# Attention-gate path reworked: load order, engine of the gate-row copies, and issue order on ScalarE, VectorE and TensorE

A Trainium2 kernel in raw Bass, reviewed for correctness before it was run.

## The reference

~~~python
import numpy as np
import jax
import jax.numpy as jnp
def _softmax(x, axis=-1):
    return jax.nn.softmax(x, axis=axis)
def _gelu(x):
    return jax.nn.gelu(x, approximate=True)
def _silu(x):
    return jax.nn.silu(x)
def _sigmoid(x):
    return jax.nn.sigmoid(x)
def _layernorm(x, axis=-1, eps=1e-05):
    m = jnp.mean(x, axis=axis, keepdims=True)
    v = jnp.var(x, axis=axis, keepdims=True)
    return (x - m) / jnp.sqrt(v + eps)
def _scatter_add(tgt, idx, src, axis=0):
    return tgt.at[idx].add(src)
def _segment_sum(src, seg, n):
    return jax.ops.segment_sum(src, seg, n)
kernel_name = 'mk_adaln_d1_jaxref_r8_2db6c0'
def setup_inputs(seed: int=0):
    np.random.seed(seed)
    _w = jnp.asarray
    def _L0_attn_setup():
        import jax, jax.numpy as jnp
        import numpy as np
        BH = 32
        BW = 32
        key = jax.random.key(seed)
        k1, k2, k3, k4 = jax.random.split(key, 4)
        B, S, K, N = (2, 256, 512, 512)
        data = jax.random.normal(k1, (B, S, K), dtype=jnp.float32)
        weight = jax.random.normal(k2, (N, K), dtype=jnp.float32) * 0.02
        bias = jax.random.normal(k3, (N,), dtype=jnp.float32) * 0.02
        Nb, Kb = (N // BH, K // BW)
        block_on = jax.random.uniform(k4, (Nb, Kb)) < 0.3
        mask = jnp.repeat(jnp.repeat(block_on, BH, axis=0), BW, axis=1).astype(jnp.int32)
        return {'data': data, 'mask': mask, 'weight': weight, 'bias': bias}
    _L0_attn_in = _L0_attn_setup()
    def _L0_ffn_setup():
        import jax, jax.numpy as jnp
        import numpy as np
        DIM = 512
        HID = 1376
        R = 16
        SCALING = 32.0 / 16.0
        def _lora_linear(x, w, a, b):
            base = jnp.einsum('bsd,od->bso', x, w)
            low = jnp.einsum('bsr,or->bso', jnp.einsum('bsd,rd->bsr', x, a), b)
            return base + low * SCALING
        key = jax.random.key(seed)
        ks = jax.random.split(key, 10)
        s_in = 1.0 / np.sqrt(DIM)
        s_hid = 1.0 / np.sqrt(HID)
        return {'x': jax.random.normal(ks[0], (4, 256, DIM), jnp.float32), 'w1': jax.random.normal(ks[1], (HID, DIM), jnp.float32) * s_in, 'w3': jax.random.normal(ks[2], (HID, DIM), jnp.float32) * s_in, 'w2': jax.random.normal(ks[3], (DIM, HID), jnp.float32) * s_hid, 'lora_A1': jax.random.normal(ks[4], (R, DIM), jnp.float32) * s_in, 'lora_B1': jax.random.normal(ks[5], (HID, R), jnp.float32) * 0.02, 'lora_A3': jax.random.normal(ks[6], (R, DIM), jnp.float32) * s_in, 'lora_B3': jax.random.normal(ks[7], (HID, R), jnp.float32) * 0.02, 'lora_A2': jax.random.normal(ks[8], (R, HID), jnp.float32) * s_hid, 'lora_B2': jax.random.normal(ks[9], (DIM, R), jnp.float32) * 0.02}
    _L0_ffn_in = _L0_ffn_setup()
    _L0_c = _w((lambda *s: np.random.randn(*s).astype(np.float32) * 0.05)(2, 512))
    _L0_wmod = _w((lambda *s: np.random.randn(*s).astype(np.float32) * 0.05)(512, 6 * 512) * 512 ** (-0.5))
    _d = {'L0_attn_data': _L0_attn_in['data'], 'L0_attn_mask': _L0_attn_in['mask'], 'L0_attn_weight': _L0_attn_in['weight'], 'L0_attn_bias': _L0_attn_in['bias'], 'L0_ffn_w1': _L0_ffn_in['w1'], 'L0_ffn_w3': _L0_ffn_in['w3'], 'L0_ffn_w2': _L0_ffn_in['w2'], 'L0_ffn_lora_A1': _L0_ffn_in['lora_A1'], 'L0_ffn_lora_B1': _L0_ffn_in['lora_B1'], 'L0_ffn_lora_A3': _L0_ffn_in['lora_A3'], 'L0_ffn_lora_B3': _L0_ffn_in['lora_B3'], 'L0_ffn_lora_A2': _L0_ffn_in['lora_A2'], 'L0_ffn_lora_B2': _L0_ffn_in['lora_B2'], 'L0_c': _L0_c, 'L0_wmod': _L0_wmod}
    _x0 = _d['L0_attn_data']
    _d['L0_attn_data'] = jax.random.normal(jax.random.fold_in(jax.random.key(seed), 1), (2, 512, 512), dtype=_x0.dtype)
    del _x0
    return _d
def reference(L0_attn_data, L0_attn_mask, L0_attn_weight, L0_attn_bias, L0_ffn_w1, L0_ffn_w3, L0_ffn_w2, L0_ffn_lora_A1, L0_ffn_lora_B1, L0_ffn_lora_A3, L0_ffn_lora_B3, L0_ffn_lora_A2, L0_ffn_lora_B2, L0_c, L0_wmod):
    def _L0_attn_ref(data, mask, weight, bias):
        import jax, jax.numpy as jnp
        import numpy as np
        BH = 32
        BW = 32
        N, K = weight.shape
        Nb, Kb = (N // BH, K // BW)
        bm = mask.reshape(Nb, BH, Kb, BW).sum(axis=(1, 3)) > 0
        wb = weight.reshape(Nb, BH, Kb, BW) * bm[:, None, :, None].astype(weight.dtype)
        w = wb.reshape(N, K)
        out = jnp.einsum('bsk,nk->bsn', data, w) + bias
        return out
    def _L0_ffn_ref(x, w1, w3, w2, lora_A1, lora_B1, lora_A3, lora_B3, lora_A2, lora_B2):
        import jax, jax.numpy as jnp
        import numpy as np
        DIM = 512
        HID = 1376
        R = 16
        SCALING = 32.0 / 16.0
        def _lora_linear(x, w, a, b):
            base = jnp.einsum('bsd,od->bso', x, w)
            low = jnp.einsum('bsr,or->bso', jnp.einsum('bsd,rd->bsr', x, a), b)
            return base + low * SCALING
        h1 = _lora_linear(x, w1, lora_A1, lora_B1)
        h3 = _lora_linear(x, w3, lora_A3, lora_B3)
        g = jax.nn.silu(h1) * h3
        return _lora_linear(g, w2, lora_A2, lora_B2)
    x = L0_attn_data
    mod = (_silu(L0_c) @ L0_wmod).reshape(L0_c.shape[0], 6, 1, -1)
    sa, ca, ga, sb, cb, gb = (mod[:, 0], mod[:, 1], mod[:, 2], mod[:, 3], mod[:, 4], mod[:, 5])
    ga = (2 * (ga >= 0) - 1) * jnp.maximum(jnp.abs(ga), 0.25)
    gb = (2 * (gb >= 0) - 1) * jnp.maximum(jnp.abs(gb), 0.25)
    h = _layernorm(x, axis=-1) * (1 + ca) + sa
    x = x + ga * _L0_attn_ref(h, L0_attn_mask, L0_attn_weight, L0_attn_bias)
    h = _layernorm(x, axis=-1) * (1 + cb) + sb
    x = x + gb * _L0_ffn_ref(h, L0_ffn_w1, L0_ffn_w3, L0_ffn_w2, L0_ffn_lora_A1, L0_ffn_lora_B1, L0_ffn_lora_A3, L0_ffn_lora_B3, L0_ffn_lora_A2, L0_ffn_lora_B2)
    return x
_drawn_inputs = setup_inputs
def setup_inputs(seed=0):
    import zlib
    import numpy as np
    out = dict(_drawn_inputs(seed))
    spreads = {}
    factors = {'L0_attn_bias': 8.0}
    for name, (base, spread) in spreads.items():
        noise = np.random.default_rng([zlib.crc32(name.encode()), seed]).standard_normal(out[name].shape)
        drawn = base * np.exp(spread * noise) if base else spread * noise
        out[name] = jnp.asarray(drawn.astype(out[name].dtype))
    for name, factor in factors.items():
        out[name] = (out[name] * factor).astype(out[name].dtype)
    return out
~~~

## The kernel before

This version passed the check below.

Parts that the change does not touch are left out, as marked.

~~~python
from contextlib import ExitStack
import numpy as np
import concourse.bass as bass
from concourse import mybir
P = 128
ALU = mybir.AluOpType
ACT = mybir.ActivationFunctionType
AX = mybir.AxisListType
F32 = mybir.dt.float32
F32R = mybir.dt.float32r
I32 = mybir.dt.int32
B, S, D, HID, R = 2, 512, 512, 1376, 16
BLOCK = 32
SCALING = 32.0 / 16.0
EPS = 1e-05
GATE_MIN = 0.25
KT = D // P
T = S // P
TILES = B * T
NORMS = 2 * TILES
HT = -(-HID // P)
WIDTH = [min(P, HID - j * P) for j in range(HT)]
NB = D // BLOCK
HALF = D // 2
SLOTS = 4
EARLY_TILES = 2
WARM_MATMULS = 28
RANKS = 4 * R
QUAD = 32
SHIFT_A, SCALE_A, GATE_A, SHIFT_F, SCALE_F, GATE_F = range(6)
# ... lines 31 to 34 left out
LORA_COLS = LORA_A2 + A2_COLS
LORA_FIRST, LORA_EARLY = 2, 4
LORA_CUTS = [(LORA_B13, LORA_B13 + 3 * P), (LORA_A13, LORA_A2), (LORA_A2, LORA_A2 + P), (LORA_B2, LORA_B13),
             (LORA_B13 + 3 * P, LORA_A13), (LORA_A2 + P, LORA_COLS)]
LORA_A = (1, 2, 5)
BLOCK_ONES, KEEP_B, KEEP_A = 0, P, P + 1
HALF_ON = P + 2
KEEP_BIAS = P + 4
IDENT = P + 6
MOD_C = IDENT + P
CONST_COLS = MOD_C + B * KT
PASSES = [(0, 0), (1, 0), (0, 1), (1, 1)]
CHUNKS = 12
LOW_DVE = (8, 9, 10, 11)
WHOLE_DVE = (4, 5, 6, 7, 9, 11)
X1_POOL = (4, 5, 6, 7)
TURN_BANKS = (1, 0, 2, 3)
GATE_COPIES = T
CENTRED = {0: 2, 1: 2, 4: 4, 5: 4, 6: 6, 8: 8, 9: 8, 10: 10}
NORMS_ACT = (2, 5, 8)
NORMS_DVE = (2, 3, 4)
X2_POOL = (0, 1, 2)
STEP_TURN = {3: 0, 4: 1, 5: 2, 6: 3}
MERGES = [("merge", r) for r in range(3 * HT)]
FIRST_MERGES = 2
FILL_H = 2
# ... lines 61 to 67 left out
SIDE_JOBS = side_jobs()
SIDE = {job: n for n, job in enumerate(SIDE_JOBS)}
def build(nc, x, mask, weight, bias, ffn, lora, wmod, consts, out):
# ... lines 71 to 73 left out
    with ExitStack() as ctx:
        def sb(name, shape, dt=F32, at=ctx):
            return at.enter_context(nc.sbuf_tensor(name, shape, dt))
        def sem(name):
            return ctx.enter_context(nc.semaphore(name))
# ... lines 79 to 106 left out
        with ExitStack() as early:
            mask_sb = sb("mask_sb", [P, KT, D], I32, at=early)
            wa = sb("wa", [P, KT, D], at=early)
            mask_part = sb("mask_part", [P, KT * NB], at=early)
# ... lines 111 to 128 left out
        gated_sum = [work[:, 1], work[:, 2]]
        gate_row_a = [mask_sb[:, b].bitcast(F32) for b in range(B)]
        acc = [ctx.enter_context(nc.psum_tensor(f"acc{t}", [P, D], F32)) for t in range(T)]
        up_a = ctx.enter_context(nc.psum_tensor("up_a", [P, S], F32))
        up_b = ctx.enter_context(nc.psum_tensor("up_b", [P, S], F32))
        side = [ctx.enter_context(nc.psum_tensor(f"side{n}", [P, 512], F32)) for n in range(2)]
# ... lines 135 to 139 left out
        wmod_a_loaded = [sem(f"wmod_a_loaded{f}") for f in range(2)]
        wmod_ga_loaded = sem("wmod_ga_loaded")
        wmod_f_loaded = sem("wmod_f_loaded")
        wmod_gf_loaded = sem("wmod_gf_loaded")
# ... lines 144 to 156 left out
        mask_out = sem("mask_out")
        block_on_ready = sem("block_on_ready")
        wa_masked = sem("wa_masked")
        wa_high_ready = sem("wa_high_ready")
# ... lines 161 to 168 left out
        gates_ready = sem("gates_ready")
        spread_out = sem("spread_out")
        gate_row_ready = sem("gate_row_ready")
        gate_row_loaded = [sem(f"gate_row_loaded{b}") for b in range(B)]
        stats_ready = sem("stats_ready")
# ... lines 174 to 212 left out
        def weight_parts(r):
            j, n = divmod(r, 3)
            if n < 2:
                half = slice(n * KT // 2, (n + 1) * KT // 2)
                src = raw[:, r % SLOTS, 0:KT * WIDTH[j]].rearrange("p (k m n) -> p k m n", k=KT // 2, m=2)
                return src, up_hi[j][:, half], up_lo[j][:, half]
            return raw[0:WIDTH[j], r % SLOTS], down_hi[j][0:WIDTH[j]], down_lo[j][0:WIDTH[j]]
        def lora_place(n):
# ... lines 221 to 223 left out
        def turn_bank(q):
            i, k = divmod(q, KT)
            return (acc[k], acc[TURN_BANKS[k]], (up_a, up_b, *side)[k])[i]
        def attn_bank(b, t):
            return acc[t] if b else front[t]
        def mask_bank(k):
            return acc[0] if k >= 2 else side[0]
        def mod_out_at(second, f):
            if second:
                return up_a[:, f * P:(f + 1) * P]
            return acc[0][:, 2 * P:3 * P] if f else up_b[:, 0:P]
        def cols_at(second, f):
            if second:
                return up_a[:, HALF + f * P:HALF + (f + 1) * P]
            return acc[0][:, 3 * P:4 * P] if f else up_a[:, 0:P]
        def mods_done(q):
            i, k = divmod(q, KT)
            return 3 if PASSES[i][1] else 1 + k // 2
        def merge_bank(r):
            return side[r] if r < FIRST_MERGES else side[SIDE[("merge", r)] % 2]
        def whole_place(q):
            return {2 * KT - 2: g, 2 * KT - 1: gate_row}[q][:] if q in (2 * KT - 2, 2 * KT - 1) else hbuf[:, q % 2]
        def low_done(q):
            by_dve = sum(n in LOW_DVE for n in range(q + 1))
            return (low_by_dve, by_dve) if q in LOW_DVE else (low_by_pool, q + 1 - by_dve)
        def h_done(q):
            by_dve = sum(n in WHOLE_DVE for n in range(q + 1))
            return (h_by_dve, by_dve) if q in WHOLE_DVE else (h_ready, q + 1 - by_dve)
        def x1_done(n):
            by_pool = sum(m in X1_POOL for m in range(n + 1))
            return (x1_by_pool, by_pool) if n in X1_POOL else (x1_by_dve, n + 1 - by_pool)
        def x2_done(n):
            by_pool = sum(m in X2_POOL for m in range(n + 1))
            return (x2_by_pool, by_pool) if n in X2_POOL else (x2_by_dve, n + 1 - by_pool)
        def gate_rows_out(n):
            return (acc[0][:, P:2 * P], front[1][:, 0:P])[n]
        block = ctx.enter_context(nc.Block())
        @block.sync
        def _(sp):
            def load_x(b):
                for t in range(T):
                    sp.dma_start(xt[:, b, t], x_rows[b, :, t]).then_inc(x_loaded[b][t], 16)
            def load_attention(k):
                sp.dma_start(mask_sb[:, k], mask[:, k]).then_inc(mask_loaded[k], 16)
                sp.dma_start(wa[:, k], weight[:, k]).then_inc(wa_loaded[k], 16)
            def load_lora(n):
                lo, hi = LORA_CUTS[n]
                sp.dma_start(lora_place(n), lora[:, lo:hi]).then_inc(lora_loaded[n], 16)
            def load_mod(lo, hi, loaded):
                sp.dma_start(wmod_sb[:, :, lo * D:hi * D], wmod_rows[:, :, lo * D:hi * D]).then_inc(loaded, 16)
            def load_first_mod(f):
                at = slice(f * D, (f + 1) * D)
                sp.dma_start(wmod_sb[:, :, at], wmod_rows[:, :, at]).then_inc(wmod_a_loaded[f], 16)
            load_x(0)
            sp.dma_start(mask_sb[:, 0], mask[:, 0]).then_inc(mask_loaded[0], 16)
            load_first_mod(0)
            sp.dma_start(wa[:, 0], weight[:, 0]).then_inc(wa_loaded[0], 16)
            load_attention(1)
            load_first_mod(1)
            load_attention(2)
            load_attention(3)
            load_x(1)
            load_mod(GATE_A, SHIFT_F, wmod_ga_loaded)
            for n in range(LORA_FIRST):
                load_lora(n)
            load_mod(SHIFT_F, GATE_F, wmod_f_loaded)
            for r in range(3 * HT):
                if r == 2:
                    load_mod(GATE_F, GATE_F + 1, wmod_gf_loaded)
                    for n in range(LORA_FIRST, len(LORA_CUTS)):
                        load_lora(n)
                if r >= SLOTS:
                    sp.wait_ge(w_ready, r - SLOTS + 1)
                sp.dma_start(raw[:, r % SLOTS], ffn[r]).then_inc(raw_loaded[r % SLOTS], 16)
            sp.wait_ge(gates_ready, 2)
            sp.wait_ge(*low_done(2 * KT - 1))
            sp.wait_ge(*low_done(CHUNKS + T - 1))
            for b in reversed(range(B)):
                for q in range(KT):
                    row = q * QUAD + b
                    sp.dma_start(gate_row_f[b][:, q * P:(q + 1) * P],
                                 gates_f[row:row + 1].unsqueeze(1).broadcast_to([1, P, P])
                                 ).then_inc(gate_row_loaded[b], 16)
            for n in range(TILES):
                sp.wait_ge(*x2_done(n))
                sp.dma_start(out_rows[n // T, :, n % T], xt[:, n // T, n % T]).then_inc(stored, 16)
            sp.wait_ge(stored, 16 * TILES)
        @block.gpsimd
        def _(pool):
            nc.gpsimd.memset(bias_raw[:], 0.0).then_inc(bias_cleared, 1)
            nc.gpsimd.memset(silu_c[:], 0.0).then_inc(silu_c_cleared, 1)
            nc.gpsimd.memset(exponent[:], -0.5).then_inc(exponent_ready, 1)
            nc.gpsimd.memset(f32(ones[:]), 1.0).then_inc(ones_ready, 1)
            def root(n, count):
                pool.wait_ge(moments_ready, n + count)
                at = slice(n, n + count)
                nc.gpsimd.tensor_scalar(rstd[:, at], moments[:, at, 1], EPS, None, ALU.add
                                        ).then_inc(variance_ready, count)
                pool.wait_ge(variance_ready, n + count)
                nc.gpsimd.tensor_tensor(rstd[:, at], rstd[:, at], exponent[:, 0:count], ALU.pow
                                        ).then_inc(rstd_ready, count)
            def low(q):
                i, k = divmod(q, KT)
                b, _ = PASSES[i]
                pool.wait_ge(high_ready, q + 1)
                if q < CHUNKS:
                    pool.wait_ge(*h_done(q))
                    src, tile = whole_place(q), (slice(None), k)
                else:
                    src = work[:, k].rearrange("p (k s) -> p k s", k=KT)
                    tile = (slice(None), slice(None), slice(k * P, (k + 1) * P))
                nc.gpsimd.tensor_tensor(ht_lo[b][tile], src, f32(ht_hi[b][tile]), ALU.subtract
                                        ).then_inc(low_by_pool, 1)
            def spread(j):
# ... lines 338 to 423 left out
        def _(act):
# ... lines 425 to 432 left out
            def bias_high():
                act.wait_ge(bias_loaded, 16 * (P // QUAD))
                nc.scalar.activation(bias_parts[:], bias_raw[:], ACT.Copy).then_inc(bias_high_ready, 1)
            def first_mod_evacuate(f):
                act.wait_ge(mod_out, 1 + f)
                nc.scalar.activation(mod_rows[:, 0, f * P:(f + 1) * P], mod_out_at(0, f), ACT.Copy
                                     ).then_inc(mod_rows_ready, 1)
            def mod_evacuate():
                act.wait_ge(mod_out, 3)
                nc.scalar.activation(mod_rows[:, 1], up_a[:, 0:HALF], ACT.Copy).then_inc(mod_rows_ready, 1)
            def norm(n):
                i, t = divmod(n, T)
# ... lines 445 to 454 left out
                i, k = divmod(q, KT)
                b, second = PASSES[i]
                act.wait_ge(turned, q + 1)
                if second:
                    act.wait_ge(attn_out, T * (b + 1))
                act.wait_ge(cols_ready, mods_done(q))
                bias_col, scale = columns_of(q)
                nc.scalar.activation(ht_hi[b][:, k], turn_bank(q)[:], ACT.Identity, bias=bias_col, scale=scale
                                     ).then_inc(high_ready, 1)
            def whole(q):
                act.wait_ge(high_ready, q + 1)
                if q >= 2:
                    act.wait_ge(*low_done(q - 2))
                bias_col, scale = columns_of(q)
                nc.scalar.activation(whole_place(q), turn_bank(q)[:], ACT.Identity, bias=bias_col, scale=scale
                                     ).then_inc(h_ready, 1)
            def modulate_tile(t):
                b, second = PASSES[3]
                act.wait_ge(turned, CHUNKS + t + 1)
                act.wait_ge(cols_ready, 3)
                src = side[SIDE[("turn", t)] % 2]
                for k in range(KT):
                    last = nc.scalar.activation(
                        work[:, t, k * P:(k + 1) * P], src[:, k * P:(k + 1) * P], ACT.Identity,
                        bias=shift[:, second, k, b:b + 1], scale=one_plus[:, second, k, b:b + 1])
                last.then_inc(h_ready, 1)
                act.wait_ge(*h_done(CHUNKS + t))
                act.wait_ge(attn_out, TILES)
                nc.scalar.activation(ht_hi[b][:, :, t * P:(t + 1) * P], work[:, t].rearrange("p (k s) -> p k s", k=KT),
                                     ACT.Copy).then_inc(high_ready, 1)
            def weight_high(r):
                act.wait_ge(merged, r + 1)
                src, dst, _ = weight_parts(r)
                nc.scalar.activation(dst, src, ACT.Copy).then_inc(w_high_ready, 1)
            def gated_high(j):
                w = WIDTH[j]
                act.wait_ge(h1_out, j + 3)
                act.wait_ge(down_weight_gated, j + 1)
                nc.scalar.activation(down_hi[j][0:w], gated_sum[j % 2][0:w], ACT.Copy).then_inc(gated_high_ready, 1)
            def gate_size(n):
                act.wait_ge(gate_out, n + 1)
                if n:
                    act.wait_ge(gates_ready, 1)
                nc.scalar.activation(gate_abs[:], gate_rows_out(n), ACT.Abs, scale=2.0
                                     ).then_inc(gate_abs_ready, 1)
            def gate_copy(q):
                act.wait_ge(spread_out, 1)
                act.wait_ge(block_on_ready, KT)
                src = acc[q][:, 2 * P:(2 + B) * P].rearrange("p (b n) -> p b n", b=B)
                nc.scalar.activation(mask_sb[:, 0:B, q * P:(q + 1) * P].bitcast(F32), src, ACT.Copy
                                     ).then_inc(gate_row_ready, 1)
            def lora_high(n):
                lo, hi = LORA_CUTS[n]
                act.wait_ge(lora_loaded[n], 16)
                nc.scalar.activation(parts[:, lo:hi], lora_place(n), ACT.Copy).then_inc(parts_high_ready, 1)
            def masked_weight_high(k):
                act.wait_ge(wa_masked, k + 1)
                nc.scalar.activation(wa_hi[k][:], wa[:, k], ACT.Copy).then_inc(wa_high_ready, 1)
            bias_high()
            norm(0)
            norm(1)
            first_mod_evacuate(0)
            masked_weight_high(0)
            high(0)
            whole(0)
            masked_weight_high(1)
            high(1)
            whole(1)
            first_mod_evacuate(1)
            masked_weight_high(2)
            high(2)
            whole(2)
            masked_weight_high(3)
            high(3)
            whole(3)
            norm(T)
            norm(T + 1)
            gate_size(0)
            norm(T + 2)
            lora_high(0)
            for q in TURN_BANKS:
                gate_copy(q)
            high(4)
            high(5)
            high(6)
            high(7)
            for n in range(1, len(LORA_CUTS)):
                lora_high(n)
            mod_evacuate()
            norm(2 * T)
            norm(2 * T + 1)
            gate_size(1)
            norm(2 * T + 2)
            weight_high(0)
            weight_high(1)
            high(8)
            high(9)
            whole(8)
            high(10)
            high(11)
            whole(10)
            weight_high(2)
            for s in range(B * HT):
                w = WIDTH[s % HT]
                more = s + 1 < HT
                act.wait_ge(h1_out, s + 1)
                if s:
                    act.wait_ge(g_low_ready, s)
                nc.scalar.activation(g[0:w], up_a[0:w], ACT.Silu).then_inc(silu_ready, 1)
                if more:
                    weight_high(3 * (s + 1))
                    weight_high(3 * (s + 1) + 1)
                if HT <= s < B * HT - 1:
                    gated_high(s - HT)
                act.wait_ge(g_ready, s + 1)
                nc.scalar.activation(g_hi[s % 2][0:w], g[0:w], ACT.Copy).then_inc(g_high_ready, 1)
                if more:
                    weight_high(3 * (s + 1) + 2)
                if s in STEP_TURN:
                    modulate_tile(STEP_TURN[s])
                if s == B * HT - 2:
                    gated_high(HT - 1)
        @block.vector
        def _(dve):
            nc.vector.memset(f32(ht_lo[1][:, 0]), 1.0).then_inc(warm_ready, 1)
            def moment(n):
                i, t = divmod(n, T)
# ... lines 582 to 613 left out
                b, second = PASSES[i]
                dve.wait_ge(high_ready, q + 1)
                dve.wait_ge(cols_ready, mods_done(q))
                if q not in (2 * KT - 2, 2 * KT - 1):
                    dve.wait_ge(*low_done(q - 2))
                nc.vector.tensor_scalar(whole_place(q), turn_bank(q)[:], one_plus[:, second, k, b:b + 1],
                                        shift[:, second, k, b:b + 1], ALU.mult, ALU.add).then_inc(h_by_dve, 1)
            def first_columns(f):
                dve.wait_ge(cols_out, 1 + f)
                src = cols_at(0, f).rearrange("p (v c b) -> p v c b", v=2, c=2)
                ks = slice(2 * f, 2 * f + 2)
                nc.vector.tensor_copy(shift[:, 0, ks], src[:, 0, :, 0:B])
                nc.vector.tensor_scalar(one_plus[:, 0, ks], src[:, 1, :, 0:B], 1.0, None, ALU.add
                                        ).then_inc(cols_ready, 1)
            def columns():
                dve.wait_ge(cols_out, 3)
                src = up_a[:, HALF:2 * HALF].rearrange("p (f v c b) -> p v f c b", f=2, v=2, c=2)
                nc.vector.tensor_copy(shift[:, 1].rearrange("p (f c) b -> p f c b", f=2), src[:, 0, :, :, 0:B])
                nc.vector.tensor_scalar(one_plus[:, 1].rearrange("p (f c) b -> p f c b", f=2),
                                        src[:, 1, :, :, 0:B], 1.0, None, ALU.add).then_inc(cols_ready, 1)
            def mask_sum(k):
                dve.wait_ge(mask_loaded[k], 16)
                nc.vector.tensor_reduce(mask_part[:, k * NB:(k + 1) * NB],
                                        mask_sb[:, k].rearrange("p (n c) -> p n c", c=BLOCK),
                                        AX.X, ALU.add).then_inc(mask_summed, 1)
            def mask_on(k):
                blocks = slice(k * NB, (k + 1) * NB)
                dve.wait_ge(mask_out, k + 1)
                nc.vector.tensor_scalar(block_on[:, blocks], mask_bank(k)[:, blocks], 0.0, None, ALU.is_gt
                                        ).then_inc(block_on_ready, 1)
            def mask_weight(k):
                blocks = slice(k * NB, (k + 1) * NB)
                dve.wait_ge(block_on_ready, k + 1)
                dve.wait_ge(wa_loaded[k], 16)
                tile = wa[:, k].rearrange("p (n c) -> p n c", c=BLOCK)
                nc.vector.tensor_tensor(tile, tile, block_on[:, blocks].unsqueeze(2).broadcast_to([P, NB, BLOCK]),
                                        ALU.mult).then_inc(wa_masked, 1)
            def gates_of(n):
                dst = (gates_a, gates_f)[n]
                dve.wait_ge(gate_abs_ready, n + 1)
                nc.vector.tensor_scalar(dst[:], gate_rows_out(n), 0.0, -0.5, ALU.is_ge, ALU.add
                                        ).then_inc(gate_sign_ready, 1)
                dve.wait_ge(gate_sign_ready, n + 1)
                nc.vector.scalar_tensor_tensor(dst[:], gate_abs[:], 2 * GATE_MIN, dst[:], ALU.max, ALU.mult
                                               ).then_inc(gates_ready, 1)
            def lora_part(n):
                lo, hi = LORA_CUTS[n]
                keep = KEEP_A if n in LORA_A else KEEP_B
                dve.wait_ge(parts_high_ready, n + 1)
                nc.vector.scalar_tensor_tensor(parts[:, lo:hi], f32(parts[:, lo:hi]), const[:, keep:keep + 1],
                                               lora_place(n), ALU.mult, ALU.add).then_inc(parts_ready, 1)
            def bias_part():
                dve.wait_ge(bias_high_ready, 1)
                nc.vector.scalar_tensor_tensor(bias_parts[:], f32(bias_parts[:]), const[:, KEEP_BIAS:KEEP_BIAS + 1],
                                               bias_raw[:], ALU.mult, ALU.add).then_inc(bias_ready, 1)
            def attn_gate(n):
                b, t = divmod(n, T)
                dve.wait_ge(attn_out, n + 1)
                dve.wait_ge(gate_row_ready, GATE_COPIES)
                if b:
                    dve.wait_ge(*x1_done(n - T))
                nc.vector.tensor_tensor(mid[n % T], attn_bank(b, t)[:], gate_row_a[b], ALU.mult).then_inc(attn_gated, 1)
            def add_x1(n):
                b, t = divmod(n, T)
                dve.wait_ge(attn_gated, n + 1)
                nc.vector.tensor_tensor(xt[:, b, t], mid[n % T], xt[:, b, t], ALU.add).then_inc(x1_by_dve, 1)
            def merge(r):
                src, _, _ = weight_parts(r)
                rows = WIDTH[r // 3] if r % 3 == 2 else P
                cols = D if r % 3 == 2 else KT * WIDTH[r // 3]
                dve.wait_ge(raw_loaded[r % SLOTS], 16 * (r // SLOTS + 1))
                dve.wait_ge(merge_out, r + 1)
                w = raw[0:rows, r % SLOTS, 0:cols]
                nc.vector.scalar_tensor_tensor(w, merge_bank(r)[0:rows, 0:cols], SCALING, w,
                                               ALU.mult, ALU.add).then_inc(merged, 1)
            def weight_low(r):
                src, high, low_part = weight_parts(r)
                dve.wait_ge(w_high_ready, r + 1)
                nc.vector.tensor_tensor(low_part, src, f32(high), ALU.subtract).then_inc(w_ready, 1)
            def down_end(n):
                b, t = divmod(n, T)
                dve.wait_ge(down_out, n + 1)
                if b:
                    nc.vector.tensor_tensor(xt[:, b, t], acc[t][:], xt[:, b, t], ALU.add).then_inc(x2_by_dve, 1)
                    return
                dve.wait_ge(gate_row_loaded[b], 16 * KT)
                nc.vector.tensor_tensor(raw[:, t], acc[t][:], gate_row_f[b][:], ALU.mult).then_inc(down_gated, 1)
                if n in X2_POOL:
                    return
                dve.wait_ge(down_gated, n + 1)
                nc.vector.tensor_tensor(xt[:, b, t], raw[:, t], xt[:, b, t], ALU.add).then_inc(x2_by_dve, 1)
            moment(0)
            moment(1)
            moment(2)
            centres(0)
            moment(3)
            dve.wait_ge(const_loaded, 16)
            nc.vector.tensor_copy(half_on[:], const[:, HALF_ON:HALF_ON + 2]).then_inc(half_on_ready, 1)
            bias_part()
            mask_sum(0)
            norm(2)
            norm(3)
            mask_on(0)
            mask_weight(0)
            first_columns(0)
            mask_sum(1)
            mask_on(1)
            mask_weight(1)
            mask_sum(2)
            mask_on(2)
            first_columns(1)
            mask_weight(2)
            mask_sum(3)
            mask_on(3)
            mask_weight(3)
            moment(4)
            moment(5)
            moment(6)
            centres(T)
            moment(7)
            gates_of(0)
            centres(T + 2)
            norm(T + 3)
            lora_part(0)
            whole(4)
            whole(5)
            whole(6)
            whole(7)
            attn_gate(0)
            attn_gate(1)
            attn_gate(2)
            attn_gate(3)
            add_x1(0)
            add_x1(1)
            add_x1(2)
            add_x1(3)
            moment(2 * T)
            moment(2 * T + 1)
            moment(2 * T + 2)
            moment(2 * T + 3)
            centres(2 * T)
            columns()
            lora_part(1)
            centres(2 * T + 2)
            norm(2 * T + 3)
            gates_of(1)
            merge(0)
            merge(1)
            for n in range(LORA_FIRST, LORA_EARLY):
                lora_part(n)
            weight_low(0)
            weight_low(1)
            whole(9)
            low(8)
            low(9)
            attn_gate(T)
            whole(11)
            low(10)
            low(11)
            merge(2)
            attn_gate(T + 1)
            merge(3)
            attn_gate(T + 2)
            merge(4)
            weight_low(2)
            weight_low(3)
            attn_gate(T + 3)
            weight_low(4)
            for s in range(B * HT):
# ... lines 783 to 815 left out
        def _(pe):
# ... lines 817 to 827 left out
            def turn(q):
# ... lines 829 to 831 left out
                if i == 1:
                    pe.wait_ge(gate_row_ready, k + 1)
                elif i == 2 and k == 0:
                    pe.wait_ge(attn_gated, T)
# ... lines 836 to 853 left out
            def mod_products(second, f):
# ... lines 855 to 862 left out
                for k in range(KT):
                    for q in range(4):
                        at = (SHIFT_F * D if second else 0) + f * D + q * P
                        last = nc.tensor.matmul(dst[q * QUAD:(q + 1) * QUAD], silu_c[:, k],
                                                wmod_sb[:, k, at:at + P], start=(k == 0), stop=(k == KT - 1))
# ... lines 868 to 872 left out
            def columns():
# ... lines 874 to 876 left out
                last.then_inc(cols_out, 1)
            def gate_rows(n):
                vector = GATE_F if n else GATE_A
                if n:
                    pe.wait_ge(wmod_gf_loaded, 16)
                    pe.wait_ge(attn_gated, 2)
                else:
                    pe.wait_ge(wmod_ga_loaded, 16)
                    pe.wait_ge(block_on_ready, KT)
                for k in range(KT):
                    for q in range(4):
# ... lines 888 to 890 left out
                last.then_inc(gate_out, 1)
            def gate_spread():
                pe.wait_ge(gates_ready, 1)
                pe.wait_ge(cols_ready, 2)
                pe.wait_ge(h_ready, KT)
                for b in range(B):
                    for q in range(KT):
                        rows = slice(q * QUAD, (q + 1) * QUAD)
                        row = q * QUAD + b
                        last = nc.tensor.matmul(acc[q][:, (2 + b) * P:(3 + b) * P],
                                                ident[rows, row:row + 1].broadcast_to([QUAD, P]), gates_a[rows],
                                                start=True, stop=True)
                last.then_inc(spread_out, 1)
            def mask_blocks(k):
                blocks = slice(k * NB, (k + 1) * NB)
                pe.wait_ge(mask_summed, k + 1)
                if k:
                    pe.wait_ge(block_on_ready, k)
                if k >= 2:
                    pe.wait_ge(h_ready, 1)
                nc.tensor.matmul(mask_bank(k)[:, blocks], const[:, BLOCK_ONES:BLOCK_ONES + P], mask_part[:, blocks],
                                 start=True, stop=True).then_inc(mask_out, 1)
            def attend_bias(b, ts=range(T)):
                if b:
                    pe.wait_ge(gate_row_ready, GATE_COPIES)
                for t in ts:
                    if b:
                        pe.wait_ge(*h_done(KT + TURN_BANKS.index(t)))
                    rows = slice(t * QUAD, (t + 1) * QUAD)
                    nc.tensor.matmul(attn_bank(b, t)[:], ones[rows], bias_parts[rows], start=True, stop=False)
# ... lines 921 to 978 left out
                                                start=(m == 0 and k == 0), stop=(m == 2 and k == KT - 1))
                last.then_inc(signal, 1)
            def down(s, t):
                b, j = divmod(s, HT)
                w = WIDTH[j]
                pe.wait_ge(g_low_ready, s + 1)
                pe.wait_ge(*((gated_low_ready, j + 1) if b else (w_ready, 3 * j + 3)))
                if j == 0:
                    pe.wait_ge(*((down_gated, t + 1) if b else (attn_gated, T + t + 1)))
                hi, lo = (h[s % 2][0:w, t * P:(t + 1) * P] for h in (g_hi, g_lo))
                nc.tensor.matmul(acc[t][:], hi, down_hi[j][0:w], start=(j == 0), stop=False)
                nc.tensor.matmul(acc[t][:], hi, down_lo[j][0:w], start=False, stop=False)
                last = nc.tensor.matmul(acc[t][:], lo, down_hi[j][0:w], start=False, stop=(j == HT - 1))
                if j == HT - 1:
                    last.then_inc(down_out, 1)
            pe.wait_ge(warm_ready, 1)
            for _ in range(WARM_MATMULS):
                nc.tensor.matmul(acc[0][:], ht_lo[1][:, 0, 0:P], ht_lo[1][:, 0], start=True, stop=True)
            pe.wait_ge(silu_c_ready, 1)
            mask_blocks(0)
            mod_products(0, 0)
            turn(0)
            first_columns(0)
            turn(1)
            turn(2)
            fill(FILL_H)
            mask_blocks(1)
            pe.wait_ge(ones_ready, 1)
            pe.wait_ge(bias_ready, 1)
            pe.wait_ge(cols_ready, 1)
            pe.wait_ge(block_on_ready, 2)
            attend_bias(0)
            attend(0, 0, 0)
            turn(3)
            attend(0, 0, 1)
            mod_products(0, 1)
            attend(0, 0, 2)
            first_columns(1)
            mask_blocks(2)
            attend(0, 1, 0)
            attend(0, 1, 1)
            mask_blocks(3)
            attend(0, 1, 2)
            attend(0, 2, 0)
            attend(0, 2, 1)
            attend(0, 2, 2)
            gate_rows(0)
            attend(0, 3, 0)
            gate_spread()
            turn(4)
            turn(5)
            turn(6)
            turn(7)
            attend_last(0)
            attend_bias(1, TURN_BANKS[:3])
            attend(1, 0, 0, TURN_BANKS[:3])
            attend_bias(1, TURN_BANKS[3:])
            attend(1, 0, 0, TURN_BANKS[3:])
            attend(1, 0, 1)
            attend(1, 0, 2)
            mod_products(1, 0)
            mod_products(1, 1)
            attend(1, 1, 0)
            columns()
            attend(1, 1, 1)
            attend(1, 1, 2)
            gate_rows(1)
            attend(1, 2, 0)
            merge(0)
            merge(1)
            turn(8)
            turn(9)
            turn(10)
            turn(11)
            attend(1, 2, 1)
            attend(1, 2, 2)
            attend_last(1)
            pe.wait_ge(parts_ready, LORA_EARLY)
            merge(2)
            for s in range(B * HT):
                more = s + 1 < HT
                if s == HT:
                    pe.wait_ge(high_ready, CHUNKS + T)
                    pe.wait_ge(low_by_pool, CHUNKS + T - len(LOW_DVE))
                pe.wait_ge(*((silu_ready, s) if s else h_done(2 * KT)))
                up(s, 0, up_a, h1_out)
                if more and s != 1:
                    merge(3 * (s + 1))
                    merge(3 * (s + 1) + 1)
                pe.wait_ge(*((g_ready, s) if s else h_done(2 * KT + 1)))
                up(s, 1, up_b, h3_out)
                if s == 1:
                    pe.wait_ge(parts_ready, len(LORA_CUTS))
                    merge(3 * (s + 1))
# ... lines 1073 to 1082 left out
def launch_inputs(x, mask, weight, bias, w1, w3, w2, a1, b1, a3, b3, a2, b2, c, wmod):
# ... lines 1084 to 1090 left out
    def stack(rows):
        return np.tile(rows, (RANKS // R, 1))
# ... lines 1093 to 1101 left out
    mods = np.array(wmod)
    for v in (SHIFT_A, SHIFT_F):
        at = slice(v * D, (v + 2) * D)
        mods[:, at] = wmod[:, at].reshape(D, 2, 2, HALF).transpose(0, 2, 1, 3).reshape(D, 2 * D)
# ... lines 1106 to 1115 left out
    return {
# ... lines 1117 to 1119 left out
        "bias": np.tile(bias, (2, 1)),
# ... lines 1121 to 1125 left out
def kernel(L0_attn_data, L0_attn_mask, L0_attn_weight, L0_attn_bias, L0_ffn_w1, L0_ffn_w3, L0_ffn_w2,
# ... lines 1127 to 1135 left out
    for name, a in launch_inputs(*(np.asarray(g) for g in given)).items():
        a = np.ascontiguousarray(a)
        arrays[f"in_{name}"] = a
        args[name] = nc.dram_tensor(f"in_{name}", a.shape, mybir.dt.from_np(a.dtype), kind="ExternalInput").ap()
    out = nc.dram_tensor("out", (B, S, D), F32, kind="ExternalOutput").ap()
# ... lines 1141 to 1143 left out
~~~

## The change

The change brings the attention gate forward so that the second batch's transposes into the `acc` banks can start sooner. The attention gate's part of the modulation weights is loaded before the second batch's `x`, and `gate_rows(0)` and `gate_spread()` each move ahead of one attention step on TensorE. `gate_size(0)` moves ahead of `norm(T + 1)` on ScalarE. The four PSUM-to-SBUF gate-row copies move from ScalarE to VectorE, leaving ScalarE free for normalisation and the high parts.

~~~diff
--- before.py
+++ after.py
@@ -281,10 +281,10 @@
             load_attention(1)
             load_first_mod(1)
             load_attention(2)
             load_attention(3)
+            load_mod(GATE_A, SHIFT_F, wmod_ga_loaded)
             load_x(1)
-            load_mod(GATE_A, SHIFT_F, wmod_ga_loaded)
             for n in range(LORA_FIRST):
                 load_lora(n)
             load_mod(SHIFT_F, GATE_F, wmod_f_loaded)
             for r in range(3 * HT):
@@ -496,14 +496,8 @@
                 if n:
                     act.wait_ge(gates_ready, 1)
                 nc.scalar.activation(gate_abs[:], gate_rows_out(n), ACT.Abs, scale=2.0
                                      ).then_inc(gate_abs_ready, 1)
-            def gate_copy(q):
-                act.wait_ge(spread_out, 1)
-                act.wait_ge(block_on_ready, KT)
-                src = acc[q][:, 2 * P:(2 + B) * P].rearrange("p (b n) -> p b n", b=B)
-                nc.scalar.activation(mask_sb[:, 0:B, q * P:(q + 1) * P].bitcast(F32), src, ACT.Copy
-                                     ).then_inc(gate_row_ready, 1)
             def lora_high(n):
                 lo, hi = LORA_CUTS[n]
                 act.wait_ge(lora_loaded[n], 16)
                 nc.scalar.activation(parts[:, lo:hi], lora_place(n), ACT.Copy).then_inc(parts_high_ready, 1)
@@ -527,14 +521,12 @@
             masked_weight_high(3)
             high(3)
             whole(3)
             norm(T)
+            gate_size(0)
             norm(T + 1)
-            gate_size(0)
             norm(T + 2)
             lora_high(0)
-            for q in TURN_BANKS:
-                gate_copy(q)
             high(4)
             high(5)
             high(6)
             high(7)
@@ -655,8 +647,14 @@
                                         ).then_inc(gate_sign_ready, 1)
                 dve.wait_ge(gate_sign_ready, n + 1)
                 nc.vector.scalar_tensor_tensor(dst[:], gate_abs[:], 2 * GATE_MIN, dst[:], ALU.max, ALU.mult
                                                ).then_inc(gates_ready, 1)
+            def gate_copy(q):
+                dve.wait_ge(spread_out, 1)
+                dve.wait_ge(block_on_ready, KT)
+                src = acc[q][:, 2 * P:(2 + B) * P].rearrange("p (b n) -> p b n", b=B)
+                nc.vector.tensor_copy(mask_sb[:, 0:B, q * P:(q + 1) * P].bitcast(F32), src
+                                     ).then_inc(gate_row_ready, 1)
             def lora_part(n):
                 lo, hi = LORA_CUTS[n]
                 keep = KEEP_A if n in LORA_A else KEEP_B
                 dve.wait_ge(parts_high_ready, n + 1)
@@ -733,8 +731,10 @@
             moment(7)
             gates_of(0)
             centres(T + 2)
             norm(T + 3)
+            for q in TURN_BANKS:
+                gate_copy(q)
             lora_part(0)
             whole(4)
             whole(5)
             whole(6)
@@ -1020,12 +1020,12 @@
             mask_blocks(3)
             attend(0, 1, 2)
             attend(0, 2, 0)
             attend(0, 2, 1)
+            gate_rows(0)
             attend(0, 2, 2)
-            gate_rows(0)
+            gate_spread()
             attend(0, 3, 0)
-            gate_spread()
             turn(4)
             turn(5)
             turn(6)
             turn(7)
~~~

## The check

The check is the build for the chip, then a run in the instruction-level simulator with its race detector on. The run must end, and the outputs must be finite and agree with the reference within bounds. The ways it can end:

A. it passes
B. a data race: two accesses to the same memory (SBUF, PSUM or DRAM) that nothing orders, a PSUM bank conflict among them
C. a semaphore race: a wait that different increments can meet, or an increment or clear that is not ordered with a wait and can change what the wait sees
D. deadlock or hang: instructions wait on each other for ever, whether the build finds the cycle, the simulator stops, or the run times out
E. NaN or inf turns up in an output or on the way
F. wrong values: finite, but they differ from the reference by more than the check allows
G. a read of memory that was never written or still holds another tile's data, or an access out of bounds
H. the build refuses the kernel: no space, an operand or instruction that the hardware rules do not allow, or a check of the builder such as low-precision accumulation
I. the chip stops the program with an error

## The review, before the run

**Copies moved to VectorE: the source banks.** `gate_copy(q)` reads columns 256:512 of `acc[q]` after `dve.wait_ge(spread_out, 1)`, which the last spread matmul raises. Before writing, `gate_spread` waits for `gates_ready` 1, `cols_ready` 2 and `h_ready` KT.
- `h_ready` 4 means ScalarE's `whole(0..3)` has finished reading `acc[0..3]`.
- `cols_ready` 2 means `first_columns(1)` has left `acc[0][:, 3P:4P]`. ScalarE's evacuation of `acc[0][:, 2P:3P]` comes before that in the same chain.
- `gates_ready` 1 follows `gate_abs_ready` 1, so both readers of `acc[0][:, P:2P]` are done.

No ScalarE access to these banks is in flight beside the VectorE read. ScalarE's next one is `high(4)`, which waits for `turned` 5.

**Overwriting the banks.** `turn(4+k)` writes `acc[TURN_BANKS[k]]` after `pe.wait_ge(gate_row_ready, k + 1)`. The copies still run `for q in TURN_BANKS`, so the order is 1, 0, 2, 3. Count 1 frees `acc[1]`, 2 frees `acc[0]`, 3 frees `acc[2]` and 4 frees `acc[3]`. VectorE is now the only incrementer, four in total, equal to `GATE_COPIES`.

**Destination `mask_sb[:, 0:B]`.** Its earlier users are the mask DMAs and VectorE's `mask_sum`. The retained `block_on_ready` KT wait follows `mask_out` 4, which follows every `mask_summed`. The readers are `attn_gate`, which waits for `gate_row_ready` 4, so the new same-engine read-after-write has a semaphore. Any later reuse of this space must already follow `attn_gate`, which reads the whole of both rows.

**Ordering once inherited from ScalarE.** `gate_row_ready` used to imply that ScalarE had passed `norm(T + 2)` and `lora_high(0)`.
- TensorE's `turn` needs the norms. `NORMS_ACT = (2, 5, 8)` and `NORMS_DVE = (2, 3, 4)` match the cumulative norms per pass, which indicates explicit waits in the omitted lines. This is an inference.
- VectorE regains the knowledge at `whole(4)`, through `high_ready` 5, before any `attn_gate`.
- `lora_part(0)` has its own `parts_high_ready` wait.
- ScalarE loses its `spread_out` wait, but `high(4)` waits on a later TensorE event.

**`gate_rows(0)` earlier.** It writes `acc[0][:, P:2P]` after `block_on_ready` KT. In VectorE order, `mask_on(3)` follows `first_columns(1)`. `mask_blocks(2)` already waited for `h_ready` 1, so `whole(0)` is out of bank 0. The mask, modulation and column groups in `acc[0]` are closed by then. The open attention groups lie in the `front` banks, so no start flag clears a live partial sum.

**Deadlock.** The chain is `gate_rows(0)`, `gate_size(0)`, `gates_of(0)`, `gate_spread`, `gate_copy`, `turn(4)`.
- `gate_rows(0)` needs mask and column work issued earlier on TensorE.
- `gate_size(0)` follows only `norm(T)`, which needs `centres(T)`, and VectorE issues that before `gates_of(0)`.
- VectorE reaches `gate_copy` after `centres(T + 2)` and `norm(T + 3)`. Neither sits behind the new wait.
- `norm(T + 1)` now waits behind `gate_size(0)`. Its result is first needed by `turn(4)`, and nothing before `gates_of(0)` needs it.
- `attend(0, 2, 2)` and `attend(0, 3, 0)` are not final attention steps. Nothing visible waits for either, so delaying them behind the gate blocks no producer.
- `whole(4)` already depended on the copies through `turned`, so placing them first on VectorE closes no cycle.

**Load order.** The moved DMA has its own semaphore, `wmod_ga_loaded`. The queue has no wait before `r >= SLOTS`, and `x_loaded` is kept per tile. No count changes.

**Build and numerics.** Source and destination are both `[P, 2, 128]` fp32, with the same bitcast view as before. VectorE may read PSUM and write SBUF. An fp32 copy changes no value, and every element is written before the copy.

The place that deserves the least trust is the changed ownership of `gate_row_ready`, because some turn and Pool lines are not shown. The visible waits close each path found.

Chances: A 93%, B 3%, C 0.5%, D 2%, E 0.2%, F 0.5%, G 0.4%, H 0.3%, I 0.1%.

Forecast: A

## The result

The version passed the check. It also gave the right result on a Trainium2 chip.

## An earlier try

An earlier version of this change deadlocked:

~~~text
DeadlockException: Deadlock detected!
simulate(): machine quiescent with 14 timeline(s) still parked — deadlock:
  core 0 I-1584: parked on DeviceAcquire { device: Engine { engine: PE, component: WAIT_STAGE }, role: OTHER, parts: DeviceParts { mask: 65535, mode: 0 } }
  core 0 I-1584: parked on SemWait { wait: SyncWait { sync_type: semaphore, id: 173, ant_name: Some("low_by_pool"), wait_mode: sem_ge_imm, wait_value: Some(5), wait_reg: None }, receive_overhead_ns: 29 }
  core 0 I-1585: parked on DeviceAcquire { device: Engine { engine: PE, component: WAIT_STAGE }, role: OTHER, parts: DeviceParts { mask: 65535, mode: 0 } }
  core 0 I-1586: parked on DeviceAcquire { device: Engine { engine: PE, component: WAIT_STAGE }, role: OTHER, parts: DeviceParts { mask: 65535, mode: 0 } }
  core 0 I-1587: parked on DeviceAcquire { device: Engine { engine: PE, component: WAIT_STAGE }, role: OTHER, parts: DeviceParts { mask: 65535, mode: 0 } }
  core 0 I-1589: parked on DeviceAcquire { device: Engine { engine: PE, component: WAIT_STAGE }, role: OTHER, parts: DeviceParts { mask: 65535, mode: 0 } }
[cut]
~~~

From that version to this one:

~~~diff
--- before.py
+++ after.py
@@ -728,37 +728,37 @@
             moment(5)
             moment(6)
             centres(T)
             moment(7)
             gates_of(0)
             centres(T + 2)
             norm(T + 3)
             for q in TURN_BANKS:
                 gate_copy(q)
+            lora_part(0)
             whole(4)
             whole(5)
             whole(6)
             whole(7)
             attn_gate(0)
             attn_gate(1)
             attn_gate(2)
             attn_gate(3)
             add_x1(0)
             add_x1(1)
             add_x1(2)
             add_x1(3)
             moment(2 * T)
             moment(2 * T + 1)
             moment(2 * T + 2)
             moment(2 * T + 3)
             centres(2 * T)
             columns()
-            lora_part(0)
             lora_part(1)
             centres(2 * T + 2)
             norm(2 * T + 3)
             gates_of(1)
             merge(0)
             merge(1)
             for n in range(LORA_FIRST, LORA_EARLY):
                 lora_part(n)
             weight_low(0)
~~~

## Which parts matter

Each of these was run through the same check:

- the change without its part at lines 285 to 286 (from `load_x(1)`) of the kernel before: passed the check
- the change without its part at lines 500 to 505 (from `def gate_copy(q):`) of the kernel before: passed the check

## Why

The run ended with right values, so every wait was met and the race detector found no unordered pair. The visible lines explain most of that, and one earlier try decides the most delicate placement.

**Source banks.** `gate_spread` writes columns 256:512 of all four `acc` banks. It first waits for `gates_ready` 1, `cols_ready` 2 and `h_ready` 4, so ScalarE's `whole(0..3)` and VectorE's `first_columns(1)` and `gates_of(0)` have left those banks. VectorE then reads behind `dve.wait_ge(spread_out, 1)`. The Trainium skill, "PSUM — Partial Sum Buffer", says that two engines in one bank and quadrant at once raise an error, so these waits are needed even where the columns differ.

**Counts and order.** The copies run as `for q in TURN_BANKS`, that is 1, 0, 2, 3. `turn(4 + k)` waits with `pe.wait_ge(gate_row_ready, k + 1)` and writes `acc[TURN_BANKS[k]]`. With `range(T)`, count 1 would free `acc[0]` while `turn(4)` overwrote the unread `acc[1]` (not run). Four increments, all now from VectorE, meet `GATE_COPIES`.

**Destination.** `block_on_ready` KT follows every `mask_sum`, so `mask_sb` can be overwritten. `attn_gate` waits for `gate_row_ready` 4 although writer and reader now share an engine.

**Where `lora_part(0)` stands.** In this version it follows the copies and precedes `whole(4)`. The earlier try put it after `columns()` on VectorE and deadlocked.

The orders in that try were these.
- TensorE: `attend_bias(1, TURN_BANKS[:3])`, then the `attend(1, 0, ...)` steps, later `columns()`, whose last matmul raises `cols_out`.
- VectorE: `whole(4..7)`, and later `columns()` with `dve.wait_ge(cols_out, 3)`, then `lora_part(0)`.

TensorE was parked on `low_by_pool` 5. By `low_done(4)` that is Pool's `low(4)`, the low part of batch 1's first chunk, which fits `attend(1, 0, ...)`; the waiting line itself is left out.

If so, TensorE had already passed `attend_bias`, whose waits include `h_done(4)`, `h_done(5)` and `h_done(6)`, or `h_by_dve` 3. That count needs `high_ready` 7, and `whole(5)` needs `low_by_pool` 4. Both visible waits of `low(4)`, `high_ready` 5 and `h_by_dve` 1, were therefore met.

So Pool was held at something between `low(3)` and `low(4)`. Only the place of `lora_part(0)` separates that version from this one, so that something needs `parts_ready` 1, directly or not. The left-out `spread(j)` is a candidate by its name.

One cycle then reads as follows. TensorE waits for Pool. Pool waits for `lora_part(0)`. VectorE could not pass `columns()` to reach it, whether or not an earlier wait already holds VectorE. `cols_out` 3 lies beyond TensorE's wait.

**The new edge in this version.** `lora_part(0)` now stands behind `spread_out`. TensorE issues `gate_spread` after `attend(0, 2, 2)`, which belongs to batch 0 and, of Pool's `low` steps, should need no more than `low(0..3)`. By the deduction above those come before Pool's hold. What else `attend` waits for is in left-out lines, so it is the run that shows that no cycle closes.

**Runs with a part left out.** Without the load reorder the version still passed, so correctness does not rest on it. Keeping the old ScalarE `def gate_copy(q):` also passed, but its calls stay removed, so that run leaves dead code and says nothing about the choice of engine.

**Not settled.** The Pool wait behind `parts_ready`, the low wait inside `attend`, and most of `turn` are in left-out lines. No run isolates the TensorE reorder, the ScalarE swap or the move to VectorE.

## On a chip

The chip run also gave the right result, so nothing stays open about values in that run. The Trainium skill, "PSUM — Partial Sum Buffer", says that the hardware does not arbitrate bank collisions, so safety at other timings rests on the waits in the code rather than on one clean run. Whether the change made the kernel faster is not shown.

## The review in hindsight

The forecast was right. The deciding steps were matching the copy order `TURN_BANKS` against `pe.wait_ge(gate_row_ready, k + 1)`, and tracing `gate_spread`'s waits back to every reader of the `acc` banks.

There is one real gap. The review closed the neighbour of the moved loop with "`lora_part(0)` has its own `parts_high_ready` wait." That checks what `lora_part(0)` needs, not who needs it. Putting four copies in front of it makes `parts_ready` 1 depend on `spread_out`, and so on TensorE's progress through `gate_spread`. The deadlock section never lists `parts_ready` as a delayed signal.

The earlier try shows that this signal matters: the same helper placed after `columns()` stopped the machine with TensorE parked on `low_by_pool` 5. The consumer that this points to is in left-out lines, so it could not have been read. The delayed increment itself was visible in the VectorE order and could have been named as open.

The review was fair to say that some turn and Pool lines are not shown. It tied that doubt to `gate_row_ready`, though, where the visible increments and waits agree, and did not name `parts_ready`.

## What to carry to other kernels

When a waiting step is inserted into an engine's program, or a step is moved later, list the semaphores raised by everything now behind a new wait, and find who waits for each on the other engines. Checking only that the moved step's own inputs are ready misses the cycle that the earlier try ran into. When several copies share one counter, match the order of the increments with the order in which the waiter reuses the banks. A run with a part left out tells something only if that part changes what the program executes.
